# Cross-attention with masked residual, normalisation and a quantised linear layer

A Trainium2 kernel in raw Bass, and a series of changes to it. Each change is traced through the code, then its result is given.

Five engines run separate streams: sync issues the transfers, tensor the matmuls, scalar the exponentials and copies, vector and gpsimd the elementwise work. The main part runs through seven entries of SEGMENTS, each a single body or a `Fori` loop, and each trip has 32 slots whose pieces come from the tables BOTH or ALONE. Pieces fill the two halves of the PSUM tensor `tile`, and `Counter.wait` turns a count within the trip, the per-trip numbers in COUNTS and the initial CREDIT of 1 into a semaphore value. After the segments, the last_rows functions finish the last eight row tiles, with `t_x` and `t_n` laid over `probs`. They are ordered among themselves by their own semaphores `ts`, which receive no CREDIT.

## The inputs

The reference program's inputs, by name, type and shape:

~~~text
x: float32 [4, 1024, 512]
ctx_1024: float32 [4, 2048, 512]
mask_BxS_bf1: bool [4, 1024]
L0_xattn_W_q: float32 [512, 512]
L0_xattn_W_k: float32 [512, 512]
L0_xattn_W_v: float32 [512, 512]
L0_xattn_W_o: float32 [512, 512]
L0_ffn_rhs: float32 [512, 512]
~~~

## The kernel

This version passes the check below. Parts that the changes do not touch are left out, as marked.

~~~python
import math
from contextlib import ExitStack
import concourse.bass as bass
from concourse import mybir
F32, F32R, BF16, U8 = mybir.dt.float32, mybir.dt.float32r, mybir.dt.bfloat16, mybir.dt.uint8
ALU, ACT, AX = mybir.AluOpType, mybir.ActivationFunctionType, mybir.AxisListType
B, SQ, SK, D, H = 4, 1024, 2048, 512, 16
DH = D // H
G = 4
P = 128
KC = D // P
QB = 512
KT = SK // P
STEPS = 2 * KT
LAG = 2
RING = 4
CTX_HALF = 256
ROWS = 256
EPS = 1e-5
ROUND = 1.5 * 2 ** 23
CLIP = 50.0
CREDIT = 1
BOTH = {
    0: [("load_orows",), ("load_xr", 0), ("load_raw", 0), ("load_x", 0)],
    2: [("split", 0)],
    3: [("O", 0, 0)], 4: [("O", 0, 1)],
    5: [("quant", 0), ("K", 0, 0)], 6: [("load_raw", 1), ("K", 0, 1)], 7: [("K", 0, 2)], 8: [("K", 0, 3)],
    9: [("V", 0, 0, 0)], 10: [("V", 0, 0, 1), ("T", 0)], 11: [("V", 0, 1, 0), ("stats", 0)],
    12: [("V", 0, 1, 1), ("F", 0), ("apply", 0)], 13: [("split", 1), ("load_xr", 1)],
    14: [("O", 1, 0)], 15: [("O", 1, 1)],
    16: [("X", 0), ("K", 1, 0), ("quant", 1)], 17: [("load_x", 1), ("K", 1, 1)], 18: [("K", 1, 2)],
    19: [("K", 1, 3), ("stats", 1)], 20: [("T", 1), ("V", 1, 0, 0), ("apply", 1)], 21: [("V", 1, 0, 1), ("X", 1)],
    22: [("Q", 0), ("F", 1)], 23: [("Q", 1)], 24: [("Q", 2)], 25: [("Q", 3)],
    26: [("V", 1, 1, 0)], 27: [("V", 1, 1, 1)],
}
ALONE = {
    0: [("load_raw", 0), ("load_x", 0), ("split", 0), ("stats", 0)], 1: [("apply", 0), ("X", 0)],
    2: [("load_raw", 1), ("load_x", 1), ("K", 0, 0), ("stats", 1)], 3: [("apply", 1), ("K", 0, 1)],
    4: [("K", 0, 2)], 5: [("K", 0, 3)], 6: [("V", 0, 0, 0)], 7: [("V", 0, 0, 1)], 8: [("X", 1), ("V", 0, 1, 0)], 9: [("V", 0, 1, 1)],
    10: [("split", 1), ("Q", 0)], 11: [("Q", 1)], 12: [("Q", 2)], 13: [("Q", 3)],
    14: [("K", 1, 0)], 15: [("K", 1, 1)], 16: [("K", 1, 2)], 17: [("K", 1, 3)],
    18: [("V", 1, 0, 0)], 19: [("V", 1, 0, 1)], 20: [("V", 1, 1, 0)], 21: [("V", 1, 1, 1)],
}
PIECES = "KVXQOTF"
STAGE_C = ("O", "T", "F", "load_orows", "load_xr", "quant")
class Segment:
    def __init__(self, a, b, c, prev, more, batches, parts, direct=()):
        self.a, self.b, self.c = a, b, c
        self.prev = prev
        self.more = more
        self.batches, self.parts = batches, parts
        self.n = (batches[1] - batches[0]) * (parts[1] - parts[0])
        self.plan = BOTH if b else ALONE
        self.direct = direct
        self.added = [kt for kt in range(KT) if kt not in direct]
        self.adds = len(self.added) - 1
    def at(self, slot):
        return [p for p in self.plan.get(slot, []) if (self.c if p[0] in STAGE_C else self.a)]
    def pieces(self, slot):
        return [p for p in self.at(slot) if p[0] in PIECES]
    def tiles(self):
        out = []
        for slot in range(STEPS):
            for p in self.pieces(slot):
                if p[0] not in "VO" or p[-1] == 0:
                    out.append(p[:-1] if p[0] in "VO" else p)
        return out
    def nth(self, *tile):
        return self.tiles().index(tile) + 1
    def adds_to(self, kt):
        return max(self.added.index(kt), 1) if kt in self.added else None
DIRECT4, DIRECT7 = (3, 7, 11, 15), (2, 4, 6, 9, 11, 13, 15)
SEGMENTS = [
    Segment(1, 0, 0, 0, 0, (-1, 0), (0, 4)),
    Segment(1, 1, 0, 0, 1, (0, 1), (0, 1), DIRECT4),
    Segment(1, 1, 0, 1, 1, (0, 1), (1, 4), DIRECT4),
    Segment(1, 1, 1, 1, 1, (1, 3), (0, 4), DIRECT4),
    Segment(0, 1, 1, 1, 1, (3, 4), (0, 3), DIRECT4),
    Segment(0, 1, 1, 1, 0, (3, 4), (3, 4), DIRECT4),
    Segment(0, 0, 0, 1, 0, (4, 5), (0, 1), DIRECT4),
]
COUNTS = {
    "x_loaded": (32, 0, 0), "raw_loaded": (32, 0, 0), "orows_loaded": (0, 0, 32), "xr_loaded": (0, 0, 32),
    "k_loaded0": (0, 64, 0), "k_loaded1": (0, 64, 0), "k_loaded2": (0, 64, 0), "k_loaded3": (0, 64, 0),
    "v_loaded0": (0, 16, 0), "v_loaded1": (0, 16, 0), "v_loaded2": (0, 16, 0), "v_loaded3": (0, 16, 0),
    "q_loaded0": (0, 64, 0), "q_loaded1": (0, 64, 0),
    "hi_stored0": (96, 0, 0), "hi_stored1": (96, 0, 0), "lo_stored0": (96, 0, 0), "lo_stored1": (96, 0, 0),
    "v_stored": (64, 0, 0), "o_stored": (0, 64, 0), "y_stored": (0, 0, 32),
    "denoms_spread": (0, 32, 0), "recips_stored": (0, 32, 0), "recips_loaded": (0, 32, 0),
    "scores_full": (0, 64, 0), "step_summed": (0, 32, 0), "acc_summed": (0, 2, 0),
    "tile_full": (18, 0, 6),
    "exp_done": (0, 64, 0), "hi_done": (14, 0, 0), "v_copied": (4, 0, 0), "qT_copied": (0, 0, 2),
    "denoms_copied": (0, 2, 0), "sums_copied": (0, 2, 0),
    "clip_done": (0, 32, 0), "add_done": (0, 2 * (KT - 1 - len(DIRECT4)), 0), "lo_done": (14, 0, 0), "recips_ready": (0, 2, 0),
    "dve_chain": (4, 0, 14), "var_ready": (2, 0, 2), "xn_ready": (2, 0, 0),
    "x1_done": (0, 0, 2), "rounded": (0, 0, 2), "q8_ready": (0, 0, 2), "y_scaled": (0, 0, 2),
    "ctx_hi_done": (2, 0, 0), "ctx_split": (2, 0, 0), "rstd_ready": (2, 0, 2), "y_added": (0, 0, 2),
    "attn_normed": (0, 4, 0), "attn_split": (0, 2, 0),
}
class Counter:
    def __init__(self, sems, s, it):
        self.sems, self.it, self.s = sems, it, s
        self.seg = SEGMENTS[s] if s < len(SEGMENTS) else None
    def per(self, name, seg):
        a, b, c = COUNTS[name]
        return a * seg.a + b * seg.b + c * seg.c
    def wait_alone(self, eng, name, k):
        self.wait(eng, name, k)
        eng.sem_inc(self.sems["waits_alone"], 1)
    def wait(self, eng, name, k):
        base = CREDIT + sum(self.per(name, g) * g.n for g in SEGMENTS[:self.s]) + k
        if self.seg is None or self.seg.n == 1:
            if base >= 1:
                eng.wait_ge(self.sems[name], base)
            return
        per = self.per(name, self.seg)
        assert base >= 1, (name, k, self.s)
        eng.wait_ge(self.sems[name], self.it * per + base if per else base)
def program(nc, x, ctxT, mask, wqT, wkT, wvT, woT, rhsT, out):
    es = ExitStack()
    with es:
        def sb(name, shape, dt=F32):
            return es.enter_context(nc.sbuf_tensor(name, shape, dt))
        def pb(name, shape, dt=F32):
            return es.enter_context(nc.psum_tensor(name, shape, dt))
        def sem(name):
            return es.enter_context(nc.semaphore(name))
        k_parts = nc.dram_tensor("k_parts", (B * G, 2, P, SK), F32).ap()
        q_parts = nc.dram_tensor("q_parts", (B * G, 2, P, SQ), F32).ap()
        v_parts = nc.dram_tensor("v_parts", (B * G, P, KT, P), F32).ap()
        o_parts = nc.dram_tensor("o_parts", (B * G, 2, P, SQ), F32).ap()
        recip_row = nc.dram_tensor("recip_row", (G, QB), F32).ap()
# ... lines 133 to 137 left out
        ident_bf = sb("ident_bf", [P, P], BF16)
        ones = sb("ones", [P, DH])
        mask_u8 = sb("mask_u8", [P, B * SQ // P], U8)
        mask_f = sb("mask_f", [P, B * SQ // P])
        mask_cur = sb("mask_cur", [P, 1])
# ... lines 143 to 160 left out
        qT = sb("qT", [P, KC, P], BF16)
        stats = sb("stats", [P, 6])
        mean_var = sb("mean_var", [P, 2])
        var_eps = sb("var_eps", [P, 1])
# ... lines 165 to 171 left out
        den_c = sb("den_c", [P, G * QB // P])
        recip_c = sb("recip_c", [P, G * QB // P])
        w_amax = sb("w_amax", [P, KC])
        w_scale = sb("w_scale", [P, KC])
        w_inv = sb("w_inv", [P, KC])
        rhs_raw = acc
        rhs_q8 = v_sb[:, :, :].rearrange("p a b -> p (a b)").bitcast(BF16)[:, 0:KC * D].rearrange("p (c k) -> p c k", c=KC)
        scale_diag = denoms
        ones_sq = sums[:, 0:P]
        scores = pb("scores", [P, 4, QB])
        wsum = pb("wsum", [P, QB])
        dsum = pb("dsum", [P, QB])
        tile = pb("tile", [P, 2, QB])
        names = list(COUNTS)
        sems = {n: sem(n) for n in names}
        sems["waits_alone"] = sem("waits_alone")
        w_loaded, w_hi_done, w_done = sem("w_loaded"), sem("w_hi_done"), sem("w_done")
        rhs_loaded, mask_loaded, mask_done = sem("rhs_loaded"), sem("mask_loaded"), sem("mask_done")
        rhs_chain, rhs8_ready, rhs_tiles, rhs_copied = sem("rhs_chain"), sem("rhs8_ready"), sem("rhs_tiles"), sem("rhs_copied")
        const_made, diag_ready, scale_full, scale_copied = sem("const_made"), sem("diag_ready"), sem("scale_full"), sem("scale_copied")
        block = es.enter_context(nc.Block())
        NCONST = 6
        def runs(eng, body):
            for s, seg in enumerate(SEGMENTS):
                if seg.n == 1:
                    body(seg, Counter(sems, s, 0), 0)
                else:
                    with eng.Fori(0, seg.n) as it:
                        body(seg, Counter(sems, s, it), it)
        TAIL = SQ // P
        t_x = probs[:, 0:2, :, :].rearrange("p a h q -> p (a h) q")
        t_n = probs[:, 2:4, :, :].rearrange("p a h q -> p (a h) q")
        t_q8 = v_sb[:, :, :].rearrange("p a b -> p (a b)").bitcast(BF16).rearrange("p (t d) -> p t d", t=TAIL)
        t_qT = acc[:, :, :].rearrange("p a b -> p (a b)").bitcast(BF16).rearrange("p (t k q) -> p t k q", t=TAIL, k=KC)
        t_rows = [(row_hi, row_lo), (ctx_hi, ctx_lo)]
        t_stats = raw[:, 0, 0:TAIL * 6].rearrange("p (t n) -> p t n", t=TAIL)
        t_mean_var = raw[:, 0, TAIL * 6:TAIL * 8].rearrange("p (t n) -> p t n", t=TAIL)
        t_var, t_rstd, t_amax, t_scale, t_inv = (raw[:, 1, n * TAIL:(n + 1) * TAIL] for n in range(5))
        t_names = ("x_loaded", "rows_loaded0", "rows_loaded1", "rows_loaded2", "rows_loaded3", "o_full", "x1_done", "chain",
                   "var_ready", "rstd_ready", "shifted", "applied", "rounded", "q8_ready", "t_full", "qT_copied", "f_full", "y_scaled", "y_added", "y_stored")
        ts = {n: sem("t_" + n) for n in t_names}
        t_start = Counter(sems, len(SEGMENTS), 0)
        first_tile = (B - 1) * TAIL
        def last_rows_sync(sp):
            for n in ("step_summed", "add_done"):
                t_start.wait_alone(sp, n, 0)
            for half in range(2):
                sp.dma_start(t_x[:, half * 4:half * 4 + 4, :], x[first_tile + half * 4:first_tile + half * 4 + 4, :, :].rearrange("t p d -> p t d")) \
                    .then_inc(ts["x_loaded"], 16)
            t_start.wait_alone(sp, "o_stored", 0)
            t_start.wait_alone(sp, "tile_full", 0)
            for c in range(G):
                if c >= 2:
                    sp.wait_ge(ts["o_full"], 2 * (c - 1))
                for part in range(2):
                    sp.dma_start(t_rows[c % 2][part][:, :, :].bitcast(F32),
                                 o_parts[(B - 1) * G:B * G, part, :, c * ROWS:(c + 1) * ROWS].rearrange("g p t -> p g t")) \
                        .then_inc(ts[f"rows_loaded{c}"], 16)
            for t in range(TAIL):
                sp.wait_ge(ts["y_added"], t + 1)
                sp.dma_start(out[first_tile + t, :, :], t_n[:, t, :]).then_inc(ts["y_stored"], 16)
            sp.wait_ge(ts["y_stored"], 16 * TAIL)
            t_start.wait_alone(sp, "y_stored", 0)
        def last_rows_tensor(pe, three_passes):
            t_start.wait(pe, "exp_done", 0)
            t_start.wait(pe, "sums_copied", 0)
            def project(t):
                if t % 2 == 0:
                    pe.wait_ge(ts[f"rows_loaded{t // 2}"], 32)
                if t >= 4:
                    pe.wait_ge(ts["x1_done"], t - 3)
                hi, lo = t_rows[t // 2 % 2]
                rows = slice(t % 2 * P, (t % 2 + 1) * P)
                three_passes(scores[:, t % 4, :], (lambda kc: hi[:, kc, rows], lambda kc: lo[:, kc, rows]),
                             (lambda kc: w_hi["o"][:, kc, :], lambda kc: w_lo["o"][:, kc, :]), None).then_inc(ts["o_full"], 1)
            def transpose(t):
                pe.wait_ge(ts["q8_ready"], t + 1)
                if t >= 2:
                    pe.wait_ge(ts["qT_copied"], t - 1)
                for kc in range(KC):
                    last = nc.tensor.transpose(tile[:, t % 2, 0:QB // 2].bitcast(BF16)[:, kc * P:(kc + 1) * P],
                                               t_q8[:, t, kc * P:(kc + 1) * P], ident_bf[:, :])
                last.then_inc(ts["t_full"], 1)
            def feed_forward(t):
                pe.wait_ge(ts["qT_copied"], t + 1)
                if t >= 2:
                    pe.wait_ge(ts["y_scaled"], t - 1)
                for kc in range(KC):
                    last = nc.tensor.matmul((wsum, dsum)[t % 2][:, :], t_qT[:, t, kc, :], rhs_q[:, kc, :],
                                            start=(kc == 0), stop=(kc == KC - 1))
                last.then_inc(ts["f_full"], 1)
            for t in range(TAIL + 2):
                if t < TAIL:
                    project(t)
                if t >= 2:
                    transpose(t - 2)
                    feed_forward(t - 2)
        def last_rows_scalar(act):
            def apply(t):
                act.wait_ge(ts["shifted"], t + 1)
                nc.scalar.activation(t_n[:, t, :], t_x[:, t, :], ACT.Identity, bias=t_var[:, t:t + 1], scale=t_rstd[:, t:t + 1]) \
                    .then_inc(ts["applied"], 1)
            def whole(t):
                act.wait_ge(ts["rounded"], t + 1)
                nc.scalar.activation(t_q8[:, t, :], t_n[:, t, :], ACT.Copy, bias=-ROUND).then_inc(ts["q8_ready"], 1)
            def copy(t):
                act.wait_ge(ts["t_full"], t + 1)
                nc.scalar.copy(t_qT[:, t, :, :], tile[:, t % 2, 0:QB // 2].bitcast(BF16).rearrange("p (k t) -> p k t", k=KC)) \
                    .then_inc(ts["qT_copied"], 1)
            for t in range(TAIL):
                apply(t)
                whole(t)
                copy(t)
        def last_rows_vector(dve):
            chain = 0
            def link(ins):
                nonlocal chain
                chain += 1
                ins.then_inc(ts["chain"], 1)
                dve.wait_ge(ts["chain"], chain)
            def residual(t):
                dve.wait_ge(ts["x_loaded"], 32)
                dve.wait_ge(ts["o_full"], t + 1)
                nc.vector.scalar_tensor_tensor(t_x[:, t, :], scores[:, t % 4, :], mask_f[:, first_tile + t:first_tile + t + 1],
                                               t_x[:, t, :], ALU.mult, ALU.add).then_inc(ts["x1_done"], 1)
                dve.wait_ge(ts["x1_done"], t + 1)
                link(nc.vector.bn_stats(t_stats[:, t, :], t_x[:, t, :]))
                link(nc.vector.bn_aggr(t_mean_var[:, t, :], t_stats[:, t, :]))
                nc.vector.tensor_scalar(t_var[:, t:t + 1], t_mean_var[:, t, 1:2], EPS, None, ALU.add).then_inc(ts["var_ready"], 1)
            def shift(t):
                dve.wait_ge(ts["rstd_ready"], t + 1)
                nc.vector.tensor_scalar(t_var[:, t:t + 1], t_rstd[:, t:t + 1], t_mean_var[:, t, 0:1], -1.0, ALU.mult, ALU.mult) \
                    .then_inc(ts["shifted"], 1)
            def quantise(t):
                dve.wait_ge(ts["applied"], t + 1)
                link(nc.vector.tensor_reduce(t_amax[:, t:t + 1], t_n[:, t, :], AX.X, ALU.max, apply_absolute_value=True))
                link(nc.vector.tensor_scalar(t_scale[:, t:t + 1], t_amax[:, t:t + 1], 1e-12, 1.0 / 127.0, ALU.max, ALU.mult))
                link(nc.vector.reciprocal(t_inv[:, t:t + 1], t_scale[:, t:t + 1]))
                nc.vector.tensor_scalar(t_n[:, t, :], t_n[:, t, :], t_inv[:, t:t + 1], ROUND, ALU.mult, ALU.add).then_inc(ts["rounded"], 1)
            def scale(t):
                dve.wait_ge(ts["f_full"], t + 1)
                nc.vector.scalar_tensor_tensor(t_n[:, t, :], (wsum, dsum)[t % 2][:, :], t_scale[:, t:t + 1], rhs_scale[:, :],
                                               ALU.mult, ALU.mult).then_inc(ts["y_scaled"], 1)
            for t in range(TAIL + 2):
                if t < TAIL:
                    residual(t)
                    shift(t)
                if 1 <= t <= TAIL:
                    quantise(t - 1)
                if t >= 2:
                    scale(t - 2)
        def last_rows_gpsimd(pool):
            def power(t):
                pool.wait_ge(ts["var_ready"], t + 1)
                nc.gpsimd.tensor_tensor(t_rstd[:, t:t + 1], t_var[:, t:t + 1], minus_half[:, :], ALU.pow).then_inc(ts["rstd_ready"], 1)
            def add(t):
                pool.wait_ge(ts["y_scaled"], t + 1)
                nc.gpsimd.tensor_tensor(t_n[:, t, :], t_n[:, t, :], t_x[:, t, :], ALU.add).then_inc(ts["y_added"], 1)
            for t in range(TAIL + 2):
                if t < TAIL:
                    power(t)
                if t >= 2:
                    add(t - 2)
        @block.sync
        def _(sp):
            for n in names:
                sp.sem_inc(sems[n], CREDIT)
            for i, (w, src) in enumerate((("k", wkT), ("v", wvT), ("q", wqT), ("o", woT))):
                sp.dma_start(probs[:, i, :, :], src).then_inc(w_loaded, 16)
                if i == 1:
                    sp.dma_start(rhs_raw[:, :, :], rhsT).then_inc(rhs_loaded, 16)
            sp.dma_start(mask_u8[:, :], mask).then_inc(mask_loaded, 16)
            def load_k(c, j, quarter):
                src = k_parts[bass.ds(j, 1), :, :, quarter * 4 * P:(quarter + 1) * 4 * P]
                for part in range(2):
                    for twice in range(2):
                        at = 64 * twice + 32 * part
                        sp.dma_start(k_stack[at:at + DH, quarter, :, :].bitcast(F32),
                                     src[:, part].rearrange("o (h d) t -> d (o h) t", d=DH)).then_inc(sems[f"k_loaded{quarter}"], 16)
            def load_v(j, quarter):
                sp.dma_start(v_sb[:, 4 * quarter:4 * quarter + 4, :],
                             v_parts[bass.ds(j, 1), :, 4 * quarter:4 * quarter + 4, :].rearrange("o p t n -> p (o t) n")) \
                    .then_inc(sems[f"v_loaded{quarter}"], 16)
            def load_q(j, qb):
                src = q_parts[bass.ds(j, 1), :, :, qb * QB:(qb + 1) * QB]
                for r in range(4):
                    sp.dma_start(q_stack[DH * r:DH * r + DH, qb, :, :].bitcast(F32),
                                 src[:, r // 2].rearrange("o (h d) t -> d (o h) t", d=DH)).then_inc(sems[f"q_loaded{qb}"], 16)
            def iteration(seg, ct, b, c):
                j = b * G + c
                seen_hi = seen = stage = 0
                n_tile = {"V": 0}
                for slot in range(STEPS):
                    for p in seg.at(slot):
                        kind, t = p[0], p[-1]
                        if kind == "load_orows":
                            ct.wait_alone(sp, "tile_full", 0)
                            ct.wait_alone(sp, "o_stored", -32)
                            for part, dst in ((0, row_hi), (1, row_lo)):
                                sp.dma_start(dst[:, :, :].bitcast(F32),
                                             o_parts[bass.ds((b - 1) * G, G), part, :, bass.ds(c * ROWS, ROWS)].rearrange("g p t -> p g t")) \
                                    .then_inc(sems["orows_loaded"], 16)
                        elif kind == "load_xr":
                            ct.wait_alone(sp, "y_added", t)
                            sp.dma_start(xr[:, :], x[bass.ds((j - G) * 2 + t, 1), :, :].rearrange("o p d -> p (o d)")) \
                                .then_inc(sems["xr_loaded"], 16)
                        elif kind == "load_raw":
                            ct.wait_alone(sp, "ctx_split", t)
                            sp.dma_start(raw[:, :, :], ctxT[bass.ds(j + G, 1), :, :, t * CTX_HALF:(t + 1) * CTX_HALF].rearrange("o p k t -> p (o k) t")) \
                                .then_inc(sems["raw_loaded"], 16)
                        elif kind == "load_x":
                            ct.wait_alone(sp, "tile_full", seg.nth("X", 0) if t else 0)
                            sp.dma_start(x_in[:, :], x[bass.ds((j + G) * 2 + t, 1), :, :].rearrange("o p d -> p (o d)")) \
# ... lines 385 to 405 left out
                    for first, k, on in ((0, 0, seg.prev), (KT, 1, seg.b)):
                        if not on:
                            continue
                        if slot == first + 2:
                            ct.wait_alone(sp, "denoms_copied", k)
                            sp.dma_start(den_c[:, :], denoms[0:P:DH, :]).then_inc(sems["denoms_spread"], 16)
                        if slot == first + 5:
                            ct.wait_alone(sp, "recips_ready", k)
                            sp.dma_start(recip_row.rearrange("h (a j) -> (h a) j", j=G * QB // P), recip_c[:, :]).then_inc(sems["recips_stored"], 16)
                        if slot == first + 6:
                            ct.wait_alone(sp, "recips_stored", 16 * k)
                            sp.dma_start(denoms[:, :], recip_row[:, None, :].broadcast_to((G, DH, QB))) \
                                .then_inc(sems["recips_loaded"], 16)
                        if slot == first + 10:
# ... lines 420 to 425 left out
                    for p in seg.pieces(slot):
# ... lines 427 to 445 left out
                        if kind == "F":
                            ct.wait_alone(sp, "y_added", p[1] + 1)
                            sp.dma_start(out[bass.ds((j - G) * 2 + p[1], 1), :, :].rearrange("o p d -> p (o d)"), normed[:, :]) \
                                .then_inc(sems["y_stored"], 16)
            for s, seg in enumerate(SEGMENTS):
                if s == 1:
# ... lines 452 to 471 left out
        def _(pe):
# ... lines 473 to 488 left out
            def three_passes(dst, stat, mov, half):
                (sh, sl), (mh, ml) = stat, mov
                todo = [(kc, s, m) for kc in range(KC) for s, m in ((sh, mh), (sl, mh), (sh, ml))]
                lo, hi = {None: (0, len(todo)), 0: (0, len(todo) // 2), 1: (len(todo) // 2, len(todo))}[half]
                for n in range(lo, hi):
                    kc, s, m = todo[n]
                    last = nc.tensor.matmul(dst, s(kc), m(kc), start=(n == 0), stop=(n == len(todo) - 1))
                return last
            def body(seg, ct, it):
# ... lines 498 to 518 left out
                def scores_of(n):
                    qb, kt = divmod(n, KT)
                    if kt == 0:
                        ct.wait(pe, f"q_loaded{qb}", 64)
                    if qb == 0 and kt % 4 == 0:
                        ct.wait(pe, f"k_loaded{kt // 4}", 64)
                    for pair in range(2):
                        ct.wait(pe, "exp_done", 2 * n + pair - 1)
                        for h in (2 * pair, 2 * pair + 1):
                            last = nc.tensor.matmul(scores[:, h, :], k_stack[:, kt // 4, h, (kt % 4) * P:(kt % 4 + 1) * P],
                                                    q_stack[:, qb, h, :], start=True, stop=True)
                        last.then_inc(sems["scores_full"], 1)
# ... lines 531 to 550 left out
                for slot in range(STEPS):
                    if seg.b:
                        scores_of(slot)
                    for p in seg.pieces(slot):
# ... lines 555 to 597 left out
                        elif kind == "T":
                            ct.wait(pe, "q8_ready", p[1] + 1)
                            for kc in range(KC):
                                last = nc.tensor.transpose(tile[:, bank, 0:QB // 2].bitcast(BF16)[:, kc * P:(kc + 1) * P],
                                                           q8[:, kc * P:(kc + 1) * P], ident_bf[:, :])
                        else:
                            ct.wait(pe, "qT_copied", p[1] + 1)
                            for kc in range(KC):
                                last = nc.tensor.matmul(tile[:, bank, :], qT[:, kc, :], rhs_q[:, kc, :],
# ... lines 607 to 613 left out
        @block.scalar
        def _(act):
            for c in range(KC):
                act.wait_ge(rhs_tiles, c + 1)
                nc.scalar.copy(rhs_q[:, :, c * P:(c + 1) * P],
                               tile[:, c % 2, 0:QB // 2].bitcast(BF16).rearrange("p (k n) -> p k n", k=KC)).then_inc(rhs_copied, 1)
            act.wait_ge(scale_full, 1)
            nc.scalar.copy(rhs_scale[:, :], scores[:, 0, :]).then_inc(scale_copied, 1)
            def body(seg, ct, it):
                full = hi = v = t = stage = 0
                for slot in range(STEPS):
                    if seg.b:
                        kt = slot % KT
                        for pair in range(2):
                            ct.wait(act, "scores_full", 2 * slot + pair + 1)
                            if pair == 0 and (seg.prev or slot >= RING):
                                old = slot - RING
                                ct.wait(act, "step_summed", old + 1)
                                oq, ok = divmod(old % STEPS, KT)
                                if ok in seg.added:
                                    ct.wait(act, "add_done", seg.adds * (2 * (old // STEPS) + oq) + seg.adds_to(ok))
                            nc.scalar.activation(probs[:, slot % RING, 2 * pair:2 * pair + 2, :], scores[:, 2 * pair:2 * pair + 2, :],
                                                 ACT.Exp, scale=1.0 / math.sqrt(DH)).then_inc(sems["exp_done"], 1)
                    for p in seg.at(slot):
                        kind = p[0]
                        if kind == "split":
                            hf = p[1]
                            ct.wait(act, "raw_loaded", 16 * (hf + 1))
                            ct.wait(act, "tile_full", seg.nth("V", 0, 1) if hf else 0)
                            nc.scalar.copy(ctx_hi[:, :, :], raw[:, :, :]).then_inc(sems["ctx_hi_done"], 1)
                        if kind == "quant":
                            ct.wait(act, "rounded", p[1] + 1)
                            nc.scalar.activation(q8[:, :], normed[:, :], ACT.Copy, bias=-ROUND).then_inc(sems["q8_ready"], 1)
                        if kind not in PIECES or kind in "VO" and p[-1] == 0:
                            continue
                        full += 1
                        bank = (full - 1) % 2
                        if kind in "KXQVT":
                            ct.wait(act, "tile_full", full)
                        if kind in "KQ":
                            s, u = stage % 2, stage // 2
                            ct.wait(act, f"hi_stored{s}", 16 * u)
                            ct.wait(act, "lo_done", hi)
                            nc.scalar.copy(stage_hi[:, s, :], tile[:, bank, 0:ROWS]).then_inc(sems["hi_done"], 1)
                            stage += 1
                            hi += 1
                        elif kind == "X":
                            ct.wait(act, "tile_full", seg.nth("O", 1) if seg.c else 0)
                            nc.scalar.copy(row_hi[:, :, p[1] * P:(p[1] + 1) * P],
                                           tile[:, bank, :].rearrange("p (k t) -> p k t", k=KC)).then_inc(sems["hi_done"], 1)
                            hi += 1
                        elif kind == "V":
                            ct.wait(act, "v_stored", 16 * v)
                            nc.scalar.copy(v_stage[:, :], tile[:, bank, :]).then_inc(sems["v_copied"], 1)
                            v += 1
                        elif kind == "T":
                            nc.scalar.copy(qT[:, :, :], tile[:, bank, 0:QB // 2].bitcast(BF16).rearrange("p (k t) -> p k t", k=KC)) \
                                .then_inc(sems["qT_copied"], 1)
                    for first, k, on in ((0, 0, seg.prev), (KT, 1, seg.b)):
                        if on and slot == first + 1:
                            ct.wait(act, "step_summed", KT * k)
                            ct.wait(act, "attn_normed", 2 * (k - 1))
                            nc.scalar.copy(denoms[:, :], dsum[:, :]).then_inc(sems["denoms_copied"], 1)
                            ct.wait(act, "o_stored", 32 * (k - 1))
                            nc.scalar.copy(sums[:, :], wsum[:, :]).then_inc(sems["sums_copied"], 1)
            runs(act, body)
            last_rows_scalar(act)
        @block.vector
        def _(dve):
            chain = [0]
            def link(ins):
                chain[0] += 1
                ins.then_inc(rhs_chain, 1)
                dve.wait_ge(rhs_chain, chain[0])
# ... lines 688 to 709 left out
            def body(seg, ct, it):
                links = adds = full = lo = stage = var = 0
                i_c = it + sum(g.n for g in SEGMENTS[:ct.s] if g.c)
                def link2(ins):
                    nonlocal links
                    links += 1
                    ins.then_inc(sems["dve_chain"], 1)
                    ct.wait(dve, "dve_chain", links)
                def layer_stats(src):
                    nonlocal var
                    link2(nc.vector.bn_stats(stats[:, :], src))
                    dve.sem_inc(sems["waits_alone"], 1)
                    link2(nc.vector.bn_aggr(mean_var[:, :], stats[:, :]))
                    ct.wait(dve, "rstd_ready", var)
                    nc.vector.tensor_scalar(var_eps[:, :], mean_var[:, 1:2], EPS, None, ALU.add).then_inc(sems["var_ready"], 1)
                    var += 1
                lo_exp, hi_exp = math.exp(-CLIP), math.exp(CLIP)
                def row_work(p):
# ... lines 728 to 736 left out
                    elif kind == "apply":
                        ct.wait(dve, "rstd_ready", var)
                        nc.vector.tensor_scalar(x_in[:, :], x_in[:, :], mean_var[:, 0:1], rstd[:, 0:1], ALU.subtract, ALU.mult) \
                            .then_inc(sems["xn_ready"], 1)
                    elif kind == "quant":
                        ct.wait(dve, "rstd_ready", var)
                        ct.wait(dve, "y_stored", 16 * t)
                        link2(nc.vector.tensor_scalar(normed[:, :], xr[:, :], mean_var[:, 0:1], rstd[:, 0:1], ALU.subtract, ALU.mult))
                        link2(nc.vector.tensor_reduce(amax[:, :], normed[:, :], AX.X, ALU.max, apply_absolute_value=True))
                        link2(nc.vector.tensor_scalar(row_scale[:, :], amax[:, :], 1e-12, 1.0 / 127.0, ALU.max, ALU.mult))
                        link2(nc.vector.reciprocal(inv_scale[:, :], row_scale[:, :]))
                        nc.vector.tensor_scalar(normed[:, :], normed[:, :], inv_scale[:, 0:1], ROUND, ALU.mult, ALU.add) \
                            .then_inc(sems["rounded"], 1)
                    if kind not in PIECES or kind in "VO" and p[-1] == 0:
                        return
# ... lines 752 to 775 left out
                    elif kind == "F":
                        ct.wait(dve, "tile_full", full)
                        nc.vector.scalar_tensor_tensor(normed[:, :], tile[:, bank, :], row_scale[:, 0:1], rhs_scale[:, :], ALU.mult, ALU.mult) \
                            .then_inc(sems["y_scaled"], 1)
                for slot in range(STEPS):
                    if seg.b and slot:
# ... lines 782 to 810 left out
        def _(pool):
# ... lines 812 to 818 left out
            def body(seg, ct, it):
                var = 0
                def split_ctx(hf):
                    ct.wait(pool, "ctx_hi_done", hf + 1)
                    nc.gpsimd.tensor_tensor(ctx_lo[:, :, :], raw[:, :, :], ctx_hi[:, :, :].bitcast(F32), ALU.subtract) \
                        .then_inc(sems["ctx_split"], 1)
                def power():
                    nonlocal var
                    var += 1
                    ct.wait(pool, "var_ready", var)
                    nc.gpsimd.tensor_tensor(rstd[:, :], var_eps[:, :], minus_half[:, :], ALU.pow).then_inc(sems["rstd_ready"], 1)
                def normalise(k):
                    ct.wait(pool, "recips_loaded", 16 * k)
                    ct.wait(pool, "sums_copied", k)
                    nc.gpsimd.tensor_tensor(o_hi[:, :], sums[:, :], denoms[:, :], ALU.mult).then_inc(sems["attn_normed"], 1)
                    nc.gpsimd.tensor_tensor(sums[:, :], sums[:, :], denoms[:, :], ALU.mult).then_inc(sems["attn_normed"], 1)
                    ct.wait(pool, "attn_normed", 2 * k)
                    nc.gpsimd.tensor_tensor(sums[:, :], sums[:, :], o_hi[:, :].bitcast(F32), ALU.subtract).then_inc(sems["attn_split"], 1)
                for slot in range(STEPS):
                    for p in seg.at(slot):
# ... lines 839 to 842 left out
                        if p[0] == "F":
                            ct.wait(pool, "y_scaled", p[1] + 1)
                            nc.gpsimd.tensor_tensor(normed[:, :], normed[:, :], xr[:, :], ALU.add).then_inc(sems["y_added"], 1)
                    for first, k, on in ((0, 0, seg.prev), (KT, 1, seg.b)):
                        if on and slot == first + 8:
# ... lines 848 to 850 left out
def kernel(**inputs):
# ... lines 852 to 854 left out
    def chunks(w):
        return np.ascontiguousarray(w.reshape(KC, P, D).transpose(1, 0, 2))
# ... lines 857 to 866 left out
    args = {n: nc.dram_tensor(n, a.shape, mybir.dt.from_np(a.dtype), kind="ExternalInput").ap() for n, a in arrays.items()}
    y = nc.dram_tensor("y", (B * SQ // P, P, D), F32, kind="ExternalOutput").ap()
# ... lines 869 to 872 left out
~~~

## The check

Each version is built for the chip and then run in the instruction-level simulator with its race detector on. The run must end, and the outputs must be finite and agree with the reference within bounds. A version can fail by a data race (a PSUM bank conflict among them), a semaphore race, a deadlock, NaN or inf, wrong values, a read of memory that it has not written, or a refusal by the build. The simulator fills memory that was never written with NaN and refuses most reads of bytes that still belong to an earlier tile.

## Change 1, to the kernel above

~~~diff
--- before.py
+++ after.py
@@ -301,9 +301,9 @@
             def shift(t):
                 dve.wait_ge(ts["rstd_ready"], t + 1)
                 nc.vector.tensor_scalar(t_var[:, t:t + 1], t_rstd[:, t:t + 1], t_mean_var[:, t, 0:1], -1.0, ALU.mult, ALU.mult) \
-                    .then_inc(ts["shifted"], 1)
+                    .then_inc(ts["applied"], 1)
             def quantise(t):
-                dve.wait_ge(ts["applied"], t + 1)
+                dve.wait_ge(ts["applied"], 2 * t + 2)
                 link(nc.vector.tensor_reduce(t_amax[:, t:t + 1], t_n[:, t, :], AX.X, ALU.max, apply_absolute_value=True))
                 link(nc.vector.tensor_scalar(t_scale[:, t:t + 1], t_amax[:, t:t + 1], 1e-12, 1.0 / 127.0, ALU.max, ALU.mult))
                 link(nc.vector.reciprocal(t_inv[:, t:t + 1], t_scale[:, t:t + 1]))
~~~

The change makes shift raise ts["applied"] instead of ts["shifted"], and makes quantise wait for 2 * t + 2 on ts["applied"] instead of t + 1. Two things are to be checked: whether the wait of apply on ts["shifted"] is matched by enough increments of that semaphore, and whether a count of 2 * t + 2 in quantise is reached only after apply(t) has written t_n[:, t, :].

apply keeps `act.wait_ge(ts["shifted"], t + 1)`. The one line that raised "shifted" was the `then_inc` of shift, and it now names "applied". CREDIT goes only to the semaphores in `names`, so ts["shifted"] stays at 0 while apply(0) needs 1. Scalar parks there for good, no apply ever raises "applied", and whole(0) never raises q8_ready.

On vector, quantise(t - 1) runs on trip t of the loop, after shift(t). Before quantise(0), shift(0) and shift(1) have brought "applied" to 2, so its wait for 2 passes although apply(0) has not written `t_n[:, 0, :]`. That is a fault of values, but the outputs are never reached. On trip 2, shift(2) makes the count 3 and quantise(1) wants 4. The next raise by vector, shift(3), lies behind this wait, and apply is parked.

scale(0) also lies behind it, so gpsimd waits in add(0) for y_scaled at 1, tensor in transpose(0) for q8_ready at 1, and sync for o_full at 4: project(0) to project(2) have made it 3, and project(3) lies behind transpose(0). No engine can move.

Verdict: it deadlocks.

Result: the version deadlocked.

~~~text
DeadlockException: Deadlock detected!
simulate(): machine quiescent with 69 timeline(s) still parked — deadlock:
  core 0 I-10742: parked on SemWait { wait: SyncWait { sync_type: semaphore, id: 177, ant_name: Some("t_applied"), wait_mode: sem_ge_imm, wait_value: Some(4), wait_reg: None }, receive_overhead_ns: 7 }
  core 0 I-10744: parked on DeviceAcquire { device: Engine { engine: DVE, component: WAIT_STAGE }, role: OTHER, parts: DeviceParts { mask: 65535, mode: 0 } }
  core 0 I-10746: parked on DeviceAcquire { device: Engine { engine: DVE, component: WAIT_STAGE }, role: OTHER, parts: DeviceParts { mask: 65535, mode: 0 } }
  core 0 I-10748: parked on DeviceAcquire { device: Engine { engine: DVE, component: WAIT_STAGE }, role: OTHER, parts: DeviceParts { mask: 65535, mode: 0 } }
[cut]
~~~

## Change 2, to the kernel above

~~~diff
--- before.py
+++ after.py
@@ -208,7 +208,7 @@
         t_mean_var = raw[:, 0, TAIL * 6:TAIL * 8].rearrange("p (t n) -> p t n", t=TAIL)
         t_var, t_rstd, t_amax, t_scale, t_inv = (raw[:, 1, n * TAIL:(n + 1) * TAIL] for n in range(5))
         t_names = ("x_loaded", "rows_loaded0", "rows_loaded1", "rows_loaded2", "rows_loaded3", "o_full", "x1_done", "chain",
-                   "var_ready", "rstd_ready", "shifted", "applied", "rounded", "q8_ready", "t_full", "qT_copied", "f_full", "y_scaled", "y_added", "y_stored")
+                   "var_ready", "rstd_ready", "applied", "rounded", "q8_ready", "t_full", "qT_copied", "f_full", "y_scaled", "y_added", "y_stored")
         ts = {n: sem("t_" + n) for n in t_names}
         t_start = Counter(sems, len(SEGMENTS), 0)
         first_tile = (B - 1) * TAIL
@@ -268,7 +268,7 @@
                     feed_forward(t - 2)
         def last_rows_scalar(act):
             def apply(t):
-                act.wait_ge(ts["shifted"], t + 1)
+                act.wait_ge(ts["applied"], 2 * t + 1)
                 nc.scalar.activation(t_n[:, t, :], t_x[:, t, :], ACT.Identity, bias=t_var[:, t:t + 1], scale=t_rstd[:, t:t + 1]) \
                     .then_inc(ts["applied"], 1)
             def whole(t):
@@ -284,6 +284,7 @@
                 copy(t)
         def last_rows_vector(dve):
             chain = 0
+            step = lambda n: ts[n]
             def link(ins):
                 nonlocal chain
                 chain += 1
@@ -301,9 +302,9 @@
             def shift(t):
                 dve.wait_ge(ts["rstd_ready"], t + 1)
                 nc.vector.tensor_scalar(t_var[:, t:t + 1], t_rstd[:, t:t + 1], t_mean_var[:, t, 0:1], -1.0, ALU.mult, ALU.mult) \
-                    .then_inc(ts["shifted"], 1)
+                    .then_inc(ts["applied"], 1)
             def quantise(t):
-                dve.wait_ge(ts["applied"], t + 1)
+                dve.wait_ge(ts["applied"], 2 * t + 2)
                 link(nc.vector.tensor_reduce(t_amax[:, t:t + 1], t_n[:, t, :], AX.X, ALU.max, apply_absolute_value=True))
                 link(nc.vector.tensor_scalar(t_scale[:, t:t + 1], t_amax[:, t:t + 1], 1e-12, 1.0 / 127.0, ALU.max, ALU.mult))
                 link(nc.vector.reciprocal(t_inv[:, t:t + 1], t_scale[:, t:t + 1]))
~~~

The change drops the semaphore "shifted", has shift and apply both raise ts["applied"] with waits of 2 * t + 1 and 2 * t + 2, and adds a lambda step. Two things are to be checked: whether 2 * t + 1 in apply is reached only after shift(t) has written t_var, and whether 2 * t + 2 in quantise is reached only after apply(t) has written t_n.

When apply(t) tests its wait, scalar has itself added at most t to ts["applied"], from apply(0) to apply(t - 1). The other t + 1 of `2 * t + 1` must come from shift, vector's only raise of it. The Trainium skill's page "PSUM — Partial Sum Buffer" states that the vector queue is strict FIFO, so raise number t + 1 belongs to shift(t), and `t_var` is written. This place holds. No last_rows function names "shifted" any more, and nothing in last_rows_vector calls step.

Vector's loop runs residual(1) and shift(1) before quantise(0). These wait for x_loaded, o_full at 2, x1_done, chain and rstd_ready at 2. Tensor's project(1) and gpsimd's power(1) supply o_full and rstd_ready, and neither waits for apply(0).

quantise(0) waits for 2. shift(0) with apply(0) makes 2, and so does shift(0) with shift(1). A sum does not tell which engine raised it, so the wait can pass with `t_n[:, 0, :]` not yet written by apply(0). This is a semaphore race on "applied".

Verdict: it fails with a semaphore race.

Result: the version failed with a semaphore race.

~~~text
SemaphoreRace: DVE (I-10723) waits for semaphore $176 t_applied >= 2, which can be met by Activation (I-8684) (incremented it to 2) and also by DVE (I-10721) (incremented it to 3): on hardware the wait may pass after either.
~~~

## Change 3, to the kernel above

~~~diff
--- before.py
+++ after.py
@@ -268,7 +268,7 @@
                     feed_forward(t - 2)
         def last_rows_scalar(act):
             def apply(t):
-                act.wait_ge(ts["shifted"], t + 1)
+                act.wait_ge(ts["applied"], 2 * t + 1)
                 nc.scalar.activation(t_n[:, t, :], t_x[:, t, :], ACT.Identity, bias=t_var[:, t:t + 1], scale=t_rstd[:, t:t + 1]) \
                     .then_inc(ts["applied"], 1)
             def whole(t):
@@ -301,9 +301,9 @@
             def shift(t):
                 dve.wait_ge(ts["rstd_ready"], t + 1)
                 nc.vector.tensor_scalar(t_var[:, t:t + 1], t_rstd[:, t:t + 1], t_mean_var[:, t, 0:1], -1.0, ALU.mult, ALU.mult) \
-                    .then_inc(ts["shifted"], 1)
+                    .then_inc(ts["applied"], 1)
             def quantise(t):
-                dve.wait_ge(ts["applied"], t + 1)
+                dve.wait_ge(ts["applied"], 2 * t + 2)
                 link(nc.vector.tensor_reduce(t_amax[:, t:t + 1], t_n[:, t, :], AX.X, ALU.max, apply_absolute_value=True))
                 link(nc.vector.tensor_scalar(t_scale[:, t:t + 1], t_amax[:, t:t + 1], 1e-12, 1.0 / 127.0, ALU.max, ALU.mult))
                 link(nc.vector.reciprocal(t_inv[:, t:t + 1], t_scale[:, t:t + 1]))
~~~

The change has shift and apply both raise ts["applied"], with apply waiting for 2 * t + 1 and quantise for 2 * t + 2, and leaves "shifted" in t_names. Two things are to be checked: whether quantise passes its wait only after apply(t) has written t_n[:, t, :], and whether apply passes its wait only after shift(t) has written t_var[:, t:t + 1].

In vector's loop quantise(t - 1) follows shift(t), so both shift(0) and shift(1) stand before quantise(0). Each adds 1 to ts["applied"], and quantise(0) waits for 2. apply(0) on scalar also adds 1 once shift(0) has run. Between the shifts, residual(1) needs o_full at 2 and shift(1) needs rstd_ready at 2. project(1) on tensor and power(1) on gpsimd supply these without waiting for apply(0).

The Trainium skill's page "Trainium Architecture — The Big Picture" states that engines run in parallel and synchronise only through semaphores. Here apply(0) and shift(1) are unordered, and either can make the count 2. If shift(1) does, `tensor_reduce` reads `t_n[:, 0, :]` before apply(0) writes it. The wait has two possible suppliers: a semaphore race.

For apply(t), scalar's earlier applies supply at most t, so `2 * t + 1` needs t + 1 raises from shift, issued in the order of t on one queue. That place holds, and the unused name "shifted" only keeps an extra semaphore. It does not mend the wait of quantise(0).

Verdict: it fails with a semaphore race.

Result: the version failed with a semaphore race.

~~~text
SemaphoreRace: DVE (I-10723) waits for semaphore $177 t_applied >= 2, which can be met by Activation (I-8684) (incremented it to 2) and also by DVE (I-10721) (incremented it to 3): on hardware the wait may pass after either.
~~~
